# Attention batch loop peeled differently; expert weight-split helpers merged and the weight-buffer reuse wait changed

A Trainium2 kernel in raw Bass, reviewed for correctness before it was run.

## The reference

~~~python
import numpy as np
import jax
import jax.numpy as jnp
def _softmax(x, axis=-1):
    return jax.nn.softmax(x, axis=axis)
def _gelu(x):
    return jax.nn.gelu(x, approximate=True)
def _silu(x):
    return jax.nn.silu(x)
def _sigmoid(x):
    return jax.nn.sigmoid(x)
def _layernorm(x, axis=-1, eps=1e-05):
    m = jnp.mean(x, axis=axis, keepdims=True)
    v = jnp.var(x, axis=axis, keepdims=True)
    return (x - m) / jnp.sqrt(v + eps)
def _scatter_add(tgt, idx, src, axis=0):
    return tgt.at[idx].add(src)
def _segment_sum(src, seg, n):
    return jax.ops.segment_sum(src, seg, n)
kernel_name = 'mk_vit_tower_cls_d1_tok_img2048_r4_90b9dc'
def setup_inputs(seed: int=0):
    np.random.seed(seed)
    _w = jnp.asarray
    def _rec_inputs():
        import jax
        import jax.numpy as jnp
        _rk = jax.random.key(seed)
        x = -0.00178296 + 0.498989 * jax.random.normal(jax.random.fold_in(_rk, 1), (32, 256, 64, 2), jnp.float32)
        cls_tok = 0.02 * jax.random.normal(jax.random.fold_in(_rk, 5), (1, 1, 512), jnp.float32)
        return (x, cls_tok)
    x, cls_tok = _rec_inputs()
    def _L0_tok_setup():
        import jax, jax.numpy as jnp
        import numpy as np
        H, N, CCH, LLEN = (256, 64, 1, 512)
        key = jax.random.key(seed)
        k1, k2 = jax.random.split(key, 2)
        log_dt = jax.random.uniform(k1, (H,), jnp.float32, float(np.log(0.001)), float(np.log(0.1)))
        C = 0.5 * jax.random.normal(k2, (CCH, H, N, 2), jnp.float32)
        log_w_real = jnp.full((H, N), float(np.log(0.5)), jnp.float32)
        w_imag = jnp.broadcast_to(np.pi * jnp.arange(N, dtype=jnp.float32), (H, N)) + jnp.zeros((H, N), jnp.float32)
        return {'C': C, 'log_dt': log_dt, 'log_w_real': log_w_real, 'w_imag': w_imag, 'L': LLEN}
    _L0_tok_all = _L0_tok_setup()
    _L0_tok_in = {k: v for k, v in _L0_tok_all.items() if k in ('log_dt', 'log_w_real', 'w_imag')}
    del _L0_tok_all
    def _L0_attn_setup():
        import jax, jax.numpy as jnp
        import numpy as np
        EMBED_DIM = 512
        NUM_HEADS = 16
        NUM_KV_HEADS = 4
        HEAD_DIM = EMBED_DIM // NUM_HEADS
        KV_DIM = NUM_KV_HEADS * HEAD_DIM
        B, N = (2, 512)
        RMS_EPS = float(jnp.finfo(jnp.float32).eps)
        L2_EPS = 1e-12
        def _rms_norm(t):
            ms = jnp.mean(t * t, axis=-1, keepdims=True)
            return t * jax.lax.rsqrt(ms + RMS_EPS)
        key = jax.random.key(seed)
        ks = jax.random.split(key, 5)
        s = EMBED_DIM ** (-0.5)
        return {'x': jax.random.normal(ks[0], (B, N, EMBED_DIM), dtype=jnp.float32), 'Wq': jax.random.normal(ks[1], (EMBED_DIM, EMBED_DIM), dtype=jnp.float32) * s, 'Wk': jax.random.normal(ks[2], (KV_DIM, EMBED_DIM), dtype=jnp.float32) * s, 'Wv': jax.random.normal(ks[3], (KV_DIM, EMBED_DIM), dtype=jnp.float32) * s, 'Wo': jax.random.normal(ks[4], (EMBED_DIM, EMBED_DIM), dtype=jnp.float32) * s}
    _L0_attn_all = _L0_attn_setup()
    _L0_attn_in = {k: v for k, v in _L0_attn_all.items() if k in ('Wq', 'Wk', 'Wv', 'Wo')}
    del _L0_attn_all
    def _L0_ffn_setup():
        import jax, jax.numpy as jnp
        import numpy as np
        B, S, H = (1, 512, 512)
        E, K, I = (16, 4, 352)
        IS = 704
        CAP = 256
        key = jax.random.key(seed)
        ks = jax.random.split(key, 8)
        sc = 0.02
        return {'hidden_states': jax.random.normal(ks[0], (B, S, H), jnp.float32), 'gate_w': jax.random.normal(ks[1], (E, H), jnp.float32) * sc, 'w_gate': jax.random.normal(ks[2], (E, H, I), jnp.float32) * sc, 'w_up': jax.random.normal(ks[3], (E, H, I), jnp.float32) * sc, 'w_down': jax.random.normal(ks[4], (E, I, H), jnp.float32) * sc, 'sw_gate': jax.random.normal(ks[5], (H, IS), jnp.float32) * sc, 'sw_up': jax.random.normal(ks[6], (H, IS), jnp.float32) * sc, 'sw_down': jax.random.normal(ks[7], (IS, H), jnp.float32) * sc}
    _L0_ffn_all = _L0_ffn_setup()
    _L0_ffn_in = {k: v for k, v in _L0_ffn_all.items() if k in ('gate_w', 'w_gate', 'w_up', 'w_down', 'sw_gate', 'sw_up', 'sw_down')}
    del _L0_ffn_all
    return {'x': x, 'cls_tok': cls_tok, 'L0_tok_log_dt': _L0_tok_in['log_dt'], 'L0_tok_log_w_real': _L0_tok_in['log_w_real'], 'L0_tok_w_imag': _L0_tok_in['w_imag'], 'L0_attn_Wq': _L0_attn_in['Wq'], 'L0_attn_Wk': _L0_attn_in['Wk'], 'L0_attn_Wv': _L0_attn_in['Wv'], 'L0_attn_Wo': _L0_attn_in['Wo'], 'L0_ffn_gate_w': _L0_ffn_in['gate_w'], 'L0_ffn_w_gate': _L0_ffn_in['w_gate'], 'L0_ffn_w_up': _L0_ffn_in['w_up'], 'L0_ffn_w_down': _L0_ffn_in['w_down'], 'L0_ffn_sw_gate': _L0_ffn_in['sw_gate'], 'L0_ffn_sw_up': _L0_ffn_in['sw_up'], 'L0_ffn_sw_down': _L0_ffn_in['sw_down']}
def reference(x, cls_tok, L0_tok_log_dt, L0_tok_log_w_real, L0_tok_w_imag, L0_attn_Wq, L0_attn_Wk, L0_attn_Wv, L0_attn_Wo, L0_ffn_gate_w, L0_ffn_w_gate, L0_ffn_w_up, L0_ffn_w_down, L0_ffn_sw_gate, L0_ffn_sw_up, L0_ffn_sw_down):
    import jax
    import jax.numpy as jnp
    def _L0_tok_ref(C, log_dt, log_w_real, w_imag, L):
        import jax, jax.numpy as jnp
        import numpy as np
        H, N, CCH, LLEN = (256, 64, 1, 512)
        dt = jnp.exp(log_dt)
        Cc = C[..., 0] + 1j * C[..., 1]
        w = -jnp.exp(log_w_real) + 1j * w_imag
        dtA = w * dt[:, None]
        K = dtA[:, :, None] * jnp.arange(L)
        Cm = Cc * (jnp.exp(dtA) - 1.0) / w
        K = jnp.einsum('chn,hnl->chl', Cm, jnp.exp(K))
        return 2 * K.real
    def _L0_attn_ref(x, Wq, Wk, Wv, Wo):
        import jax, jax.numpy as jnp
        import numpy as np
        EMBED_DIM = 512
        NUM_HEADS = 16
        NUM_KV_HEADS = 4
        HEAD_DIM = EMBED_DIM // NUM_HEADS
        KV_DIM = NUM_KV_HEADS * HEAD_DIM
        B, N = (2, 512)
        RMS_EPS = float(jnp.finfo(jnp.float32).eps)
        L2_EPS = 1e-12
        def _rms_norm(t):
            ms = jnp.mean(t * t, axis=-1, keepdims=True)
            return t * jax.lax.rsqrt(ms + RMS_EPS)
        Bb, Nn, C = x.shape
        scale = HEAD_DIM ** (-0.5)
        rep = NUM_HEADS // NUM_KV_HEADS
        q = jnp.einsum('bnc,oc->bno', x, Wq).reshape(Bb, Nn, NUM_HEADS, HEAD_DIM).transpose(0, 2, 1, 3)
        k = jnp.einsum('bnc,oc->bno', x, Wk).reshape(Bb, Nn, NUM_KV_HEADS, HEAD_DIM).transpose(0, 2, 1, 3)
        v = jnp.einsum('bnc,oc->bno', x, Wv).reshape(Bb, Nn, NUM_KV_HEADS, HEAD_DIM).transpose(0, 2, 1, 3)
        q = _rms_norm(q)
        k = _rms_norm(k)
        k = jnp.repeat(k, rep, axis=1)
        v = jnp.repeat(v, rep, axis=1)
        attn = jnp.einsum('bhqd,bhkd->bhqk', q, k) * scale
        attn = jax.nn.softmax(attn, axis=-1)
        y = jnp.einsum('bhqk,bhkd->bhqd', attn, v)
        vn = v / jnp.maximum(jnp.linalg.norm(v, axis=-1, keepdims=True), L2_EPS)
        y = y - jnp.sum(y * vn, axis=-1, keepdims=True) * vn
        y = y.transpose(0, 2, 1, 3).reshape(Bb, Nn, C)
        return jnp.einsum('bnc,oc->bno', y, Wo)
    def _L0_ffn_ref(hidden_states, gate_w, w_gate, w_up, w_down, sw_gate, sw_up, sw_down):
        import jax, jax.numpy as jnp
        import numpy as np
        B, S, H = (1, 512, 512)
        E, K, I = (16, 4, 352)
        IS = 704
        CAP = 256
        b, s, h = hidden_states.shape
        x = hidden_states.reshape(-1, h)
        T = x.shape[0]
        scores = jax.nn.softmax(x @ gate_w.T, axis=-1)
        topk_w, topk_i = jax.lax.top_k(scores, K)
        topk_w = topk_w / (topk_w.sum(-1, keepdims=True) + 1e-20)
        flat_i = topk_i.reshape(-1)
        flat_w = topk_w.reshape(-1)
        order = jnp.argsort(flat_i)
        se = flat_i[order]
        counts = jax.ops.segment_sum(jnp.ones_like(flat_i), flat_i, num_segments=E)
        starts = jnp.cumsum(counts) - counts
        rank = jnp.arange(T * K) - starts[se]
        tok = order // K
        slot = jnp.where(rank < CAP, rank, CAP)
        buf = jnp.full((E, CAP + 1), T, dtype=jnp.int32).at[se, slot].set(tok)[:, :CAP]
        wbuf = jnp.zeros((E, CAP + 1), x.dtype).at[se, slot].set(flat_w[order])[:, :CAP]
        xpad = jnp.concatenate([x, jnp.zeros((1, h), x.dtype)], axis=0)
        xg = xpad[buf]
        gact = jax.nn.silu(jnp.einsum('ech,ehi->eci', xg, w_gate))
        mid = gact * jnp.einsum('ech,ehi->eci', xg, w_up)
        eout = jnp.einsum('eci,eih->ech', mid, w_down) * wbuf[..., None]
        y = jnp.zeros((T + 1, h), x.dtype).at[buf.reshape(-1)].add(eout.reshape(-1, h))[:T]
        shared = jax.nn.silu(x @ sw_gate) * (x @ sw_up) @ sw_down
        return (y + shared).reshape(b, s, h)
    h = _L0_tok_ref(x, L0_tok_log_dt, L0_tok_log_w_real, L0_tok_w_imag, 512)
    h = jnp.concatenate([jnp.broadcast_to(cls_tok, (h.shape[0], 1, h.shape[2])), h], axis=1)
    h = h + _L0_attn_ref(_layernorm(h, axis=-1), L0_attn_Wq, L0_attn_Wk, L0_attn_Wv, L0_attn_Wo)
    h = h + _L0_ffn_ref(_layernorm(h, axis=-1), L0_ffn_gate_w, L0_ffn_w_gate, L0_ffn_w_up, L0_ffn_w_down, L0_ffn_sw_gate, L0_ffn_sw_up, L0_ffn_sw_down)
    return h
_drawn_inputs = setup_inputs
def setup_inputs(seed=0):
    import zlib
    import numpy as np
    out = dict(_drawn_inputs(seed))
    spreads = {'L0_tok_log_w_real': (-0.6931471824645996, 0.2)}
    factors = {}
    for name, (base, spread) in spreads.items():
        noise = np.random.default_rng([zlib.crc32(name.encode()), seed]).standard_normal(out[name].shape)
        drawn = base * np.exp(spread * noise) if base else spread * noise
        out[name] = jnp.asarray(drawn.astype(out[name].dtype))
    for name, factor in factors.items():
        out[name] = (out[name] * factor).astype(out[name].dtype)
    return out
~~~

## The kernel before

This version passed the check below.

Parts that the change does not touch are left out, as marked.

~~~python
import math
from contextlib import ExitStack
import concourse.bass as bass
from concourse import mybir
F32 = mybir.dt.float32
F32R = mybir.dt.float32r
BF16 = mybir.dt.bfloat16
I32 = mybir.dt.int32
U32 = mybir.dt.uint32
ALU = mybir.AluOpType
ACT = mybir.ActivationFunctionType
AX = mybir.AxisListType
P = 128
BATCH = 32
HS = 256
NS = 64
D = 512
JW = 128
IW = D // JW
J1, J2 = 8, 16
NT = J1 + J2 + IW
TWO_PI = 2.0 * math.pi
SIN_SCALE = TWO_PI * (1.0 - 2.0 ** -22)
ROUND = 1.5 * 2.0 ** 23
# ... lines 25 to 31 left out
def zero_semaphores(nc, sems):
    with nc.Block() as block:
        @block.gpsimd
        def _(pool):
            for s in sems:
                pool.sem_clear(s)
def tokens_from_s4(nc, x, log_dt, log_w_real, w_imag, tok):
    HG = 8
    STEPS = HS // HG
    AA_DONE, FRAC_DONE = 2, 15
    with ExitStack() as ctx:
        def sb(name, shape, dt=F32):
            return ctx.enter_context(nc.sbuf_tensor(name, shape, dt))
        sems = []
        def sem(name):
            sems.append(ctx.enter_context(nc.semaphore(name)))
# ... lines 48 to 58 left out
        X, Y = tf[:, :, 0:J2], texp[:, :, 12:12 + J2]
        signs = sb("s4_signs", [P, 8])
        A = sb("s4_A", [P, HS, IW])
        B = sb("s4_B", [P, HS, IW])
# ... lines 63 to 66 left out
        G = [sb(f"s4_G{s}", [P, HG, IW, 32]) for s in range(2)]
        e1 = [sb(f"s4_e1{s}", [P, HG, J1, J2]) for s in range(2)]
        e2 = [sb(f"s4_e2{s}", [P, HG, J1, J2]) for s in range(2)]
        E = [sb(f"s4_E{s}", [P, HG, J1, J2]) for s in range(2)]
        out = [sb(f"s4_out{s}", [P, HG, JW]) for s in range(2)]
        psX = [ctx.enter_context(nc.psum_tensor(f"s4_psX{s}", [P, 2, 2, P], F32)) for s in range(2)]
        psO = [ctx.enter_context(nc.psum_tensor(f"s4_psO{s}", [P, HG, JW], F32)) for s in range(2)]
# ... lines 74 to 96 left out
        def _(sp):
# ... lines 98 to 113 left out
            load(1, 1)
            with sp.Fori(0, STEPS // 2 - 1) as it:
                for s in range(2):
                    sp.wait_ge(c_split, it * 2 + s + 1)
# ... lines 118 to 124 left out
        def _(pool):
# ... lines 126 to 131 left out
            for lo, stride, n in ((0, J2, J1), (J1, 1, J2), (J1 + J2, JW, IW)):
                step(pool.iota(mult[:, lo:lo + n], [[stride, n]], base=0, channel_multiplier=0,
                               allow_small_or_imprecise_dtypes=True))
            step(pool.memset(ident[:, :], 0.0))
            step(pool.affine_select(out=ident[:, :], in_=ident[:, :], compare_op=ALU.not_equal, fill=1.0,
# ... lines 137 to 141 left out
            pool.sem_inc(e_ready, 2)
            with pool.Fori(0, STEPS // 2) as it:
                for s in range(2):
                    at = it * 2 + s
# ... lines 146 to 151 left out
        def _(pe):
# ... lines 153 to 159 left out
            pe.sem_inc(c_turned, 2)
            with pe.Fori(0, STEPS // 2) as it:
                for s in range(2):
                    pe.wait_ge(c_split, it * 2 + s + 1)
# ... lines 164 to 168 left out
                for s in range(2):
# ... lines 170 to 173 left out
                    for h in range(HG):
                        last = pe.matmul(psO[s][:, h, :], G[s][:, h, :, :].rearrange("p i c -> p (i c)"),
                                         E[s][:, h, :, :].rearrange("p a b -> p (a b)"), start=True, stop=True)
                    last.then_inc(mm, 1)
        @block.scalar
        def _(act):
# ... lines 180 to 200 left out
            act.sem_inc(o_ready, 2)
            with act.Fori(0, STEPS // 2) as it:
                for s in range(2):
                    act.wait_ge(c_in[s], it * 64 + 64)
# ... lines 205 to 216 left out
        def _(dve):
# ... lines 218 to 294 left out
            dve.sem_inc(e_parts, 2)
            with dve.Fori(0, STEPS // 2) as it:
                for s in range(2):
                    at = it * 2 + s
# ... lines 299 to 313 left out
H, KV, HD = 16, 4, 32
R = H // KV
TOK = HS + 1
QT = HS // P
CC = D // P
QKV_W = D + 2 * KV * HD
LN_EPS = 1e-5
RMS_EPS = 2.0 ** -23
ATT_SCALE = HD ** -0.5
EXP_LN = "natural_log_exp_and_others"
def constants(nc, c):
    with ExitStack() as ctx:
        zeroed = ctx.enter_context(nc.semaphore("const_zeroed"))
        diag_zeroed = ctx.enter_context(nc.semaphore("const_diag_zeroed"))
# ... lines 328 to 344 left out
def attention_weights(nc, Wq, Wk, Wv, Wo, c):
    with ExitStack() as ctx:
        wq = ctx.enter_context(nc.sbuf_tensor("aw_wq", [P, R, D], F32))
        wk = ctx.enter_context(nc.sbuf_tensor("aw_wk", [P, D], F32))
        wv = ctx.enter_context(nc.sbuf_tensor("aw_wv", [P, D], F32))
        wo = ctx.enter_context(nc.sbuf_tensor("aw_wo", [P, CC, R, KV, HD], F32))
        ps = [ctx.enter_context(nc.psum_tensor(f"aw_ps{s}", [P, 2, 512], F32)) for s in range(2)]
        loaded = ctx.enter_context(nc.semaphore("aw_loaded"))
        turned = ctx.enter_context(nc.semaphore("aw_turned"))
        hi_done = ctx.enter_context(nc.semaphore("aw_hi"))
        lo_done = ctx.enter_context(nc.semaphore("aw_lo"))
        block = ctx.enter_context(nc.Block())
        JOBS = CC + R
# ... lines 358 to 401 left out
def attention(nc, tok, cls_tok, h1, c):
    with ExitStack() as ctx:
        def sb(name, shape, dt=F32):
            return ctx.enter_context(nc.sbuf_tensor("at_" + name, shape, dt))
        def pairs(name, shape, dt=F32):
            return [sb(f"{name}{i}", shape, dt) for i in range(2)]
        def sem(name):
            return ctx.enter_context(nc.semaphore("at_" + name))
# ... lines 410 to 443 left out
        col = sb("col", [P, 16])
        cl = sb("cl", [P, 2 * R, BATCH])
        clw = sb("clw", [P, 4, R, BATCH])
        cly = pairs("cly", [P, R, BATCH], F32R)
        clsrow = sb("clsrow", [BATCH, D])
        clsout = sb("clsout", [BATCH, D])
        S = [ctx.enter_context(nc.psum_tensor(f"at_S{i}", [P, 2, 2, HS], F32)) for i in range(2)]
        O = ctx.enter_context(nc.psum_tensor("at_O", [P, 2, HS], F32))
        G = [ctx.enter_context(nc.psum_tensor(f"at_G{i}", [P, 512], F32)) for i in range(3)]
# ... lines 453 to 473 left out
        rq_r = sem("rq_r")
        rv_r = sem("rv_r")
        q_r = sem("q_r")
        kw_r = sem("kw_r")
        ta_d = sem("ta_d")
        tb_d = sem("tb_d")
        qh_r = sem("qh_r")
        wv_r = sem("wv_r")
        kh_r = sem("kh_r")
        ql_r = sem("ql_r")
        kl_r = sem("kl_r")
        cst = sem("cst")
        sc_d = sem("sc_d")
        pc_r = sem("pc_r")
        pq_r = sem("pq_r")
        s_d = sem("s_d")
        p_r = sem("p_r")
        ps_r = sem("ps_r")
        o_d = sem("o_d")
        o_r = sem("o_r")
        oc_r = sem("oc_r")
        cl_r = sem("cl_r")
        lns = sem("lns")
        rs_r = sem("rs_r")
        m1_r = sem("m1_r")
        d_d = sem("d_d")
        t1_r = sem("t1_r")
        t2_r = sem("t2_r")
        y_r = sem("y_r")
        yh_r = sem("yh_r")
        yl_r = sem("yl_r")
        wo_d = sem("wo_d")
        ho_r = sem("ho_r")
        fin = [sem(f"fin{i}") for i in range(12)]
        block = ctx.enter_context(nc.Block())
        STK = 5 * KV
        h1r = h1.rearrange("(b t) d -> b t d", t=TOK)
        def run_stages(eng, ln, a_stage, after_cls, iteration, last, cls):
            ln(0)
            a_stage(0, 1)
            after_cls()
            ln(1)
            a_stage(1, 0)
            ln(2)
            iteration(0, 0, True, True, False)
            with eng.Fori(0, (BATCH - 4) // 2) as k:
                for j in range(2):
                    iteration(k * 2 + (j + 1), (j + 1) % 2, True, True, True)
            iteration(BATCH - 3, 1, True, True, True)
            iteration(BATCH - 2, 0, False, True, True)
            iteration(BATCH - 1, 1, False, False, True)
            last(BATCH - 1, (BATCH - 1) % 2)
            cls()
        @block.sync
        def _(sp):
            sp.dma_start(clsrow[:, :], cls_tok.rearrange("a b d -> (a b) d").to_broadcast([BATCH, D])).then_inc(cls_in, 16)
            def ln(a):
                for t in range(QT):
                    if isinstance(a, int) and a == 0:
                        src = cls_tok.rearrange("a b d -> (a b) d").to_broadcast([P, D])
                    else:
                        sp.wait_ge(xn_r, a * 2 + (t - 1))
                        src = tok[a - 1, P * t:P * t + P, :] if isinstance(a, int) else \
                            tok[bass.ds(a - 1, 1), P * t:P * t + P, :].rearrange("a p d -> (a p) d")
                    sp.dma_start(xt[t][:, :], src).then_inc(x_in[t], 16)
            def stack(a):
                sp.wait_ge(ql_r, a * 2 + 2)
                sp.wait_ge(kl_r, a * 2 + 2)
                if not (isinstance(a, int) and a == 1):
                    sp.wait_ge(s_d, a * 8 - 8)
                for g in range(KV):
                    gs = slice(HD * g, HD * g + HD)
                    sp.dma_start(st[0:HD, g, :, :].bitcast(F32), qkh[gs, :, :].bitcast(F32)).then_inc(st_in, 16)
                    sp.dma_start(st[HD:2 * HD, g, 0:R, :].bitcast(F32), qkh[gs, 0:R, :].bitcast(F32)).then_inc(st_in, 16)
                    sp.dma_start(st[HD:2 * HD, g, R, :].bitcast(F32), qkl[gs, R, :].bitcast(F32)).then_inc(st_in, 16)
                    sp.dma_start(st[2 * HD:3 * HD, g, 0:R, :].bitcast(F32), qkl[gs, 0:R, :].bitcast(F32)).then_inc(st_in, 16)
                    sp.dma_start(st[2 * HD:3 * HD, g, R, :].bitcast(F32), qkh[gs, R, :].bitcast(F32)).then_inc(st_in, 16)
            def a_stage(a, pa):
                if a > 0:
                    stack(a)
            def load_res(c):
                for t in range(QT):
                    if not (isinstance(c, int) and c == 0):
                        sp.wait_ge(ho_r, c * 2 + (t - 1))
                    src = tok[c, P * t:P * t + P, :] if isinstance(c, int) else \
                        tok[bass.ds(c, 1), P * t:P * t + P, :].rearrange("a p d -> (a p) d")
                    sp.dma_start(res[t][:, :], src).then_inc(res_in[t], 16)
            def store(c, t):
                sp.wait_ge(ho_r, c * 2 + (t + 1))
                dst = h1r[c, 1 + P * t:1 + P * t + P, :] if isinstance(c, int) else \
                    h1r[bass.ds(c, 1), 1 + P * t:1 + P * t + P, :].rearrange("a p d -> (a p) d")
                sp.dma_start(dst, ho[t][:, :]).then_inc(h_out[t], 16)
            def iteration(n, p, has_ln, has_a, has_c):
# ... lines 567 to 578 left out
            def cls():
# ... lines 580 to 582 left out
                for t in range(QT):
                    sp.wait_ge(h_out[t], 16 * BATCH)
            run_stages(sp, ln, a_stage, lambda: None, iteration, last, cls)
        @block.tensor
        def _(pe):
# ... lines 588 to 639 left out
            def after_cls():
                pe.wait_ge(cst, 3)
                mm(S[0][:, 0, 0, 0:R], diag[:, :], col[:, 0:R], True, True).then_inc(fin[0], 1)
            def cls_scores(b):
                pe.wait_ge(kl_r, b * 2 + 4)
# ... lines 645 to 658 left out
            def scores(b, r):
                if r == 0:
                    pe.wait_ge(st_in, b * (16 * STK) + 16 * STK)
                for u in range(2):
# ... lines 663 to 666 left out
                    for j in range(2):
                        g = 2 * u + j
                        for kt in range(2):
                            last = mm(S[u][:, j, kt, :], st[:, g, R, P * kt:P * kt + P], st[:, g, r, :], True, True)
                    last.then_inc(s_d, 1)
            def values(b, r, p):
# ... lines 673 to 680 left out
                for g in range(KV):
                    gs = slice(HD * g, HD * g + HD)
                    last = mm(O[gs, 1, :], ones[:, :], ps[r % 2][:, g, :], True, True)
                last.then_inc(o_d, 1)
            def v_part(c, n):
                pe.wait_ge(m1_r, c + 1)
                pe.wait_ge(kl_r, n * 2 + 4 if n is not None else 2 * BATCH + 2)
                if not (isinstance(c, int) and c == 0):
                    pe.wait_ge(t1_r, c * 2)
                    pe.wait_ge(ho_r, c * 2)
                for i in range(2):
                    mm(G[i][:, :], diag[:, :], m1[:, 2 * i:2 * i + 2, :].rearrange("p r q -> p (r q)"),
                       True, True).then_inc(d_d, 1)
            def output(c, t, a):
                pe.wait_ge(yl_r, c + 1)
                if a is not None:
                    pe.wait_ge(kw_r if t == 0 else kl_r, a * 2 + 1)
                else:
                    pe.wait_ge(ql_r, 2 * BATCH + 2)
                    pe.wait_ge(t1_r, c * 2 + 2)
                    if t == 0:
# ... lines 702 to 740 left out
            def cls():
                pe.wait_ge(fin[5], 1)
                pe.wait_ge(ho_r, 2 * BATCH)
                mm(G[0][:, 0:R * BATCH], diag[:, :], clw[:, 2, :, :].rearrange("p r b -> p (r b)"), True, True)\
                    .then_inc(fin[6], 1)
                pe.wait_ge(fin[9], 1)
                for r in range(R):
                    for i, (yp, ww) in enumerate(((cly[0], "wo_h"), (cly[1], "wo_h"), (cly[0], "wo_l"))):
                        last = mm(G[1][0:BATCH, :], yp[:, r, :], c_[ww][:, r, :],
                                  r == 0 and i == 0, r == R - 1 and i == 2)
                last.then_inc(fin[11], 1)
# ... lines 752 to 883 left out
        def _(dve):
            def ln_stats(a):
# ... lines 886 to 888 left out
                for t in range(QT):
                    dve.wait_ge(stats, a * 2 + (t + 1))
                    dve.nop(nofuse=True)
                    dve.bn_aggr(stat[t][:, 6:8], stat[t][:, 0:6]).then_inc(aggr, 1)
            def ln_apply(a):
# ... lines 894 to 1029 left out
            def cls():
                dve.wait_ge(cl_r, BATCH)
                n4 = [P, R, BATCH]
                dve.tensor_tensor(clw[:, 0, :, :], cl[:, 0:R, :], bc(col[:, 10:10 + R], n4, [2]), ALU.add).then_inc(fin[2], 1)
                dve.tensor_tensor(clw[:, 1, :, :], cl[:, R:2 * R, :], bc(col[:, R:2 * R], n4, [2]), ALU.add).then_inc(fin[3], 1)
                dve.wait_ge(fin[2], 1)
                dve.tensor_scalar(clw[:, 2, :, :], clw[:, 0, :, :], col[:, 8:9], None, ALU.mult, ALU.bypass).then_inc(fin[5], 1)
                dve.wait_ge(fin[6], 1)
                dve.scalar_tensor_tensor(out=clw[:, 3, :, :], in0=G[0][:, 0:R * BATCH].rearrange("p (r b) -> p r b", r=R),
                                         scalar=col[:, 9:10], in1=clw[:, 0, :, :], op0=ALU.mult, op1=ALU.subtract).then_inc(fin[2], 1)
                dve.wait_ge(fin[2], 2)
# ... lines 1041 to 1046 left out
                dve.wait_ge(cls_in, 16)
                dve.tensor_tensor(clsout[:, :], G[1][0:BATCH, :], clsrow[:, :], ALU.add).then_inc(fin[10], 1)
            run_stages(dve, ln, a_stage, after_cls, iteration, last, cls)
T = BATCH * TOK
E = 16
TOPK = 4
CAP = 256
SLOTS = E * CAP
PAD = P
IS = 704
IC = IS // P
REST = IS - IC * P
NK = IC + 1
TB = 4
BT = TB * P
BLOCKS = T // BT
TAIL = T - BLOCKS * BT
SILU = "silu_and_others"
FAR = 65536.0
def split_weights(nc, name, jobs):
    with ExitStack() as ctx:
        raw = [ctx.enter_context(nc.sbuf_tensor(f"{name}_raw{i}", list(hi.shape), F32)) for i, (_, hi, _) in enumerate(jobs)]
        loaded = [ctx.enter_context(nc.semaphore(f"{name}_loaded{i}")) for i in range(len(jobs))]
        hi_done = ctx.enter_context(nc.semaphore(name + "_hi"))
# ... lines 1071 to 1085 left out
def shared_ffn_and_routing(nc, h1, gate_w, sw_gate, sw_up, sw_down, xn_all, table, out):
    with ExitStack() as ctx:
        def sb(name, shape, dt=F32):
            return ctx.enter_context(nc.sbuf_tensor("ff_" + name, shape, dt))
        def pairs(name, shape, dt=F32):
            return [sb(f"{name}{i}", shape, dt) for i in range(2)]
        def sem(name):
            return ctx.enter_context(nc.semaphore("ff_" + name))
# ... lines 1094 to 1122 left out
        L = sb("L", [P, TB, E])
# ... lines 1124 to 1138 left out
        TP = [ctx.enter_context(nc.psum_tensor(f"ff_T{i}", [P, 512], F32)) for i in range(2)]
        GU = [[ctx.enter_context(nc.psum_tensor(f"ff_GU{i}{j}", [P, 512], F32)) for j in range(2)] for i in range(2)]
        DN = [ctx.enter_context(nc.psum_tensor(f"ff_D{i}", [P, 512], F32)) for i in range(2)]
        with ExitStack() as setup:
            s_pool = setup.enter_context(nc.semaphore("fs_pool"))
            s_dve = setup.enter_context(nc.semaphore("fs_dve"))
            s_in = setup.enter_context(nc.semaphore("fs_in"))
            s_pe = setup.enter_context(nc.semaphore("fs_pe"))
            s_act = setup.enter_context(nc.semaphore("fs_act"))
            s_out = setup.enter_context(nc.semaphore("fs_out"))
# ... lines 1149 to 1161 left out
            def _(pool):
                pool.iota(iota_e[:, :], [[1, E]], base=0, channel_multiplier=0, allow_small_or_imprecise_dtypes=True)
                pool.iota(tok_id[:, :], [[P, TB]], base=0, channel_multiplier=1, allow_small_or_imprecise_dtypes=True)
                pool.iota(empty[:, :, 0], [[1, SLOTS // P]], base=0, channel_multiplier=SLOTS // P).then_inc(s_pool, 1)
                pool.memset(ident[:, :], 0.0)
# ... lines 1167 to 1204 left out
        split_weights(nc, "fw", [
            (sw_gate.rearrange("(c p) i -> p c i", p=P), wgu[0][:, :, 0:IS], wgu[1][:, :, 0:IS]),
            (sw_up.rearrange("(c p) i -> p c i", p=P), wgu[0][:, :, IS:2 * IS], wgu[1][:, :, IS:2 * IS]),
            (sw_down[0:IC * P, :].rearrange("(c p) d -> p c d", p=P), wd[0][:, :, :], wd[1][:, :, :])])
        h_in = [sem(f"h_in{p}") for p in range(2)]
        stored = [sem(f"stored{p}") for p in range(2)]
# ... lines 1211 to 1234 left out
        ml_r = sem("ml_r")
        dn_d = sem("dn_d")
        res_r = sem("res_r")
        block = ctx.enter_context(nc.Block())
        RT = 20
# ... lines 1240 to 1243 left out
        def width(n):
            return tiles_of(n) * rows_of(n)
        def blocks(eng, iteration):
            iteration(0, 0, 0)
            with eng.Fori(0, (BLOCKS - 4) // 2) as k:
                iteration(k * 2 + 1, 1, k)
                iteration(k * 2 + 2, 0, k + 1)
# ... lines 1251 to 1282 left out
        def _(pool):
            def iteration(n, p, h):
                pool.wait_ge(slot_r, n + 1)
                pool.nop(nofuse=True)
                for t in range(tiles_of(n)):
                    for k in range(TOPK):
# ... lines 1289 to 1296 left out
        def _(pe):
# ... lines 1298 to 1321 left out
            def up(n, k):
# ... lines 1323 to 1328 left out
                for o, cs in jobs:
                    m = cs.stop - cs.start
                    for cc in range(CC):
                        for i, (ww, xx) in enumerate(((0, xh), (0, xl), (1, xh))):
                            last = mm(o[0:m, 0:w], wgu[ww][:, cc, cs], xx[:, cc, 0:w],
                                      cc == 0 and i == 0, cc == CC - 1 and i == 2)
                last.then_inc(gu_d, 1)
            def turn_logits(n):
                r = rows_of(n)
                pe.wait_ge(lt_r, n + 1)
                pe.nop(nofuse=True)
                for t in range(tiles_of(n)):
                    last = pe.transpose(TP[1][0:r, 2 * E * t:2 * E * t + 2 * E], lt[:, r * t:r * t + r], ident[0:2 * E, 0:2 * E])
                last.then_inc(lg_d, 1)
            def counts(n):
                r, nt = rows_of(n), tiles_of(n)
                pe.wait_ge(M_r, n + 1)
                o = TP[1][0:r, 128:128 + 5 * E].rearrange("p (t e) -> p t e", e=E)
                mm(o[:, 0:nt, :], before[0:r, 0:r], chosen[0:r, 0:nt, :], True, nt == 1)
                for t in range(1, nt):
                    mm(o[:, t:nt, :], ones[0:r, 0:r], chosen[0:r, 0:nt - t, :], False, t == nt - 1)
# ... lines 1350 to 1353 left out
            def down(n):
                r = rows_of(n)
                pe.wait_ge(ml_r, n * NK + NK)
                for t in range(tiles_of(n)):
                    if not (is0(n) and t < 2):
                        pe.wait_ge(res_r, n * 4 + (t - 1))
                    ts = slice(r * t, r * t + r)
                    passes = [(m[:, k, ts], ww[:, k, :]) for k in range(IC) for m, ww in ((mh, wd[0]), (ml, wd[0]), (mh, wd[1]))]
                    passes += [(mh[:, IC, ts], wdr[0][:, :]), (mh[:, IC, ts], wdr[1][:, :])]
                    for i, (a, b) in enumerate(passes):
                        last = mm(DN[t % 2][0:r, :], a, b, i == 0, i == len(passes) - 1)
                    last.then_inc(dn_d, 1)
            def iteration(n, p, h):
                gate(n)
# ... lines 1368 to 1380 left out
        def _(act):
# ... lines 1382 to 1399 left out
            def m_hi(n, k):
                w, m = width(n), (P if k < IC else REST)
                act.wait_ge(mf_r, n * NK + (k + 1))
                if k == 0 and not is0(n):
                    act.wait_ge(dn_d, n * 4)
                act.activation(mh[0:m, k, 0:w], mf[k % 2][0:m, 0:w], ACT.Copy).then_inc(mh_r, 1)
            def iteration(n, p, h):
# ... lines 1407 to 1432 left out
        def _(dve):
            def stats(n, p, h):
# ... lines 1435 to 1441 left out
                dve.wait_ge(st_r, n + 1)
                dve.nop(nofuse=True)
                for t in range(nt):
                    last = dve.bn_aggr(mv[0:r, t, :], stat[0:r, t, :])
# ... lines 1446 to 1473 left out
            def residual(n, p):
                r = rows_of(n)
                for t in range(tiles_of(n)):
                    dve.wait_ge(dn_d, n * 4 + (t + 1))
                    dve.tensor_tensor(hb[p][0:r, t, :], DN[t % 2][0:r, :], hb[p][0:r, t, :], ALU.add).then_inc(res_r, 1)
            class Steps:
# ... lines 1480 to 1492 left out
            def choose(n):
# ... lines 1494 to 1497 left out
                step(n, dve.tensor_tensor(ex[0:r, 0:nt, :], ex[0:r, 0:nt, :], bc(den[0:r, 0:nt], [r, nt, E], [2]), ALU.mult))
                dve.nop(nofuse=True)
                for t in range(nt):
                    last = dve.max(top[0:r, t, :], ex[0:r, t, :])
                step(n, last)
                dve.nop(nofuse=True)
                for t in range(nt):
                    last = dve.max_index(topi[0:r, t, :], top[0:r, t, :], ex[0:r, t, :])
                step(n, last)
                step(n, dve.tensor_copy(idx[0:r, 0:nt, :], topi[0:r, 0:nt, 0:TOPK]))
                step(n, dve.tensor_tensor(oh[0:r, 0:nt, :, :], bc(idx[0:r, 0:nt, :], [r, nt, TOPK, E], [3]),
                                          iota_e[0:r, :].unsqueeze(1).unsqueeze(1).to_broadcast([r, nt, TOPK, E]), ALU.is_equal))
                with nc.allow_low_precision(reason="zeros and ones"):
                    dve.tensor_reduce(chosen[0:r, 0:nt, :], oh[0:r, 0:nt, :, :].rearrange("p t k e -> p t e k"),
                                      AX.X, ALU.add).then_inc(M_r, 1)
# ... lines 1513 to 1563 left out
EI = 352
EK = 3
EROWS = [P, P, EI - 2 * P]
ST = CAP // P
def experts(nc, xn_all, table, w_gate, w_up, w_down, out):
    with ExitStack() as ctx:
        def sb(name, shape, dt=F32):
            return ctx.enter_context(nc.sbuf_tensor("ex_" + name, shape, dt))
        def pairs(name, shape, dt=F32):
            return [sb(f"{name}{i}", shape, dt) for i in range(2)]
        def sem(name):
            return ctx.enter_context(nc.semaphore("ex_" + name))
        ident = sb("ident", [P, P])
        raw_gu = pairs("raw_gu", [P, CC, 2, EI])
        raw_d = pairs("raw_d", [P, EK, D])
        wgu = [pairs(f"wgu{p}", [P, CC, 2, EI], F32R) for p in range(2)]
        wd = [pairs(f"wd{p}", [P, EK, D], F32R) for p in range(2)]
        gi = pairs("gi", [P, ST, 2], I32)
        si = pairs("si", [P, ST, 2], I32)
        xg = pairs("xg", [P, ST, D])
        xh = sb("xh", [P, CC, CAP], F32R)
        xl = sb("xl", [P, CC, CAP], F32R)
# ... lines 1586 to 1590 left out
        TP = [ctx.enter_context(nc.psum_tensor(f"ex_T{i}", [P, 512], F32)) for i in range(2)]
        GU = [ctx.enter_context(nc.psum_tensor(f"ex_GU{i}", [P, 2, CAP], F32)) for i in range(EK)]
        DN = [ctx.enter_context(nc.psum_tensor(f"ex_D{i}", [P, 512], F32)) for i in range(2)]
# ... lines 1594 to 1608 left out
        ml_r = sem("ml_r")
        dn_d = sem("dn_d")
        y_r = sem("y_r")
        added = sem("added")
        block = ctx.enter_context(nc.Block())
        def is_(e, *values):
            return isinstance(e, int) and e in values
        def each_expert(eng, iteration):
            iteration(0, 0, 0)
            with eng.Fori(0, (E - 4) // 2) as k:
                iteration(k * 2 + 1, 1, k)
                iteration(k * 2 + 2, 0, k + 1)
# ... lines 1621 to 1623 left out
        def _(sp):
            def at(t, e):
                return t[e] if isinstance(e, int) else t[bass.ds(e, 1)].rearrange("a x y -> (a x) y")
            def weights(e, p):
                if not is_(e, 0, 1):
                    sp.wait_ge(wl_r, e * EK - EK)
                for i, w in enumerate((w_gate, w_up)):
                    sp.dma_start(raw_gu[p][:, :, i, :], at(w, e).rearrange("(c p) i -> p c i", p=P)).then_inc(w_in[i][p], 16)
                sp.dma_start(raw_d[p][:, 0:2, :], at(w_down, e)[0:2 * P, :].rearrange("(c p) d -> p c d", p=P)).then_inc(w_in[2][p], 16)
                sp.dma_start(raw_d[p][0:EROWS[2], 2, :], at(w_down, e)[2 * P:EI, :]).then_inc(w_in[2][p], 16)
            tabs = table.rearrange("(e t p) w -> e p t w", t=ST, p=P)
            def slots_of(e):
                return tabs[e] if isinstance(e, int) else tabs[bass.ds(e, 1)].rearrange("a p t w -> (a p) t w")
            def iteration(e, p, h):
# ... lines 1638 to 1642 left out
                if not is_(e, E - 2, E - 1):
                    sp.wait_ge(added, e * (16 * ST) + 16 * ST)
                    sp.dma_start(si[p][:, :, :], slots_of(e + 2)).then_inc(si_in[p], 16)
            for e in range(2):
# ... lines 1647 to 1654 left out
        def _(pool):
            def gather(e, p, h):
                pool.wait_ge(gi_in[p], h * 16 + 16)
                if not is_(e, 0, 1):
                    pool.wait_ge(xT_d, e * ST - ST)
                pool.nop(nofuse=True)
                for t in range(ST):
                    pool.indirect_dma_start(out=xg[p][:, t, :], out_offset=None, in_=xn_all[:, :],
                                            in_offset=bass.IndirectOffsetOnAxis(ap=gi[p][:, t, 0:1].bitcast(U32), axis=0))\
                        .then_inc(xg_in[p], 16)
            def scatter(e, p, h):
                pool.wait_ge(si_in[p], h * 16 + 16)
                for t in range(ST):
                    pool.wait_ge(y_r, e * ST + (t + 1))
                    if not (is_(e, 0) and t == 0):
                        pool.wait_ge(added, e * (16 * ST) + 16 * t)
                    pool.nop(nofuse=True)
                    pool.indirect_dma_start(out=out[:, :], out_offset=bass.IndirectOffsetOnAxis(ap=si[p][:, t, 0:1].bitcast(U32), axis=0),
                                            in_=ye[t][:, :], in_offset=None, compute_op=ALU.add).then_inc(added, 16)
# ... lines 1674 to 1683 left out
            each_expert(pool, iteration)
            pool.wait_ge(added, 16 * ST * E)
        @block.tensor
        def _(pe):
            def mm(o, a, b, start, stop):
                return pe.matmul(o, a, b, start=start, stop=stop)
            def turn(e, p, h):
                pe.wait_ge(xg_in[p], h * 32 + 32)
                for t in range(ST):
                    if not is_(e, 0):
                        pe.wait_ge(xl_r, e * ST + (t - 1))
                    for cc in range(CC):
                        last = pe.transpose(TP[t][:, P * cc:P * cc + P], xg[p][:, t, P * cc:P * cc + P], ident[:, :])
                    last.then_inc(xT_d, 1)
            def up(e, p, k):
                m = EROWS[k]
                if not is_(e, 0):
                    pe.wait_ge(mf_r, e * EK + (k - 2))
                for j in range(2):
                    for cc in range(CC):
                        for i, (w, x) in enumerate(((0, xh), (0, xl), (1, xh))):
                            last = mm(GU[k][0:m, j, :], wgu[p][w][:, cc, j, P * k:P * k + m], x[:, cc, :],
                                      cc == 0 and i == 0, cc == CC - 1 and i == 2)
                last.then_inc(gu_d, 1)
            def down(e, p):
                pe.wait_ge(ml_r, e * EK + EK)
                pe.wait_ge(wl_r, e * EK + EK)
                for t in range(ST):
                    if not is_(e, 0):
                        pe.wait_ge(y_r, e * ST + (t - 1))
                    for k in range(EK):
                        m = EROWS[k]
                        for i, (a, w) in enumerate(((mh, 0), (ml, 0), (mh, 1))):
                            last = mm(DN[t][:, :], a[0:m, k, P * t:P * t + P], wd[p][w][0:m, k, :],
                                      k == 0 and i == 0, k == EK - 1 and i == 2)
                    last.then_inc(dn_d, 1)
            def iteration(e, p, h):
                pe.wait_ge(xl_r, e * ST + ST)
                pe.wait_ge(wl_r, e * EK + 2)
                for k in range(EK):
                    up(e, p, k)
                if not is_(e, E - 1):
                    turn(e + 1, 1 - p, h + p)
                down(e, p)
            pe.wait_ge(ident_r, 1)
            turn(0, 0, 0)
            each_expert(pe, iteration)
        def weight_part(e, p, i):
            if i < 2:
                return raw_gu[p][:, :, i, :], wgu[p][0][:, :, i, :], wgu[p][1][:, :, i, :]
            return raw_d[p][:, :, :], wd[p][0][:, :, :], wd[p][1][:, :, :]
        def weight_pieces(p, i):
            if i < 2:
                return [weight_part(None, p, i)]
            return [(raw_d[p][:, 0:2, :], wd[p][0][:, 0:2, :], wd[p][1][:, 0:2, :]),
                    (raw_d[p][0:EROWS[2], 2, :], wd[p][0][0:EROWS[2], 2, :], wd[p][1][0:EROWS[2], 2, :])]
        @block.scalar
        def _(act):
            act.preload_act_table_set(SILU)
            def split_hi(e, p, h, i):
                act.wait_ge(w_in[i][p], h * 16 + 16 if i < 2 else h * 32 + 32)
                if not is_(e, 0, 1) and i == 0:
                    act.wait_ge(dn_d, e * ST - 2 * ST)
                for raw, hi, lo in weight_pieces(p, i):
                    last = act.activation(hi, raw, ACT.Copy)
                last.then_inc(wh_r, 1)
            def x_hi(e):
                for t in range(ST):
                    act.wait_ge(xT_d, e * ST + (t + 1))
                    act.activation(xh[:, :, P * t:P * t + P], TP[t][:, :].rearrange("p (c q) -> p c q", c=CC), ACT.Copy)\
                        .then_inc(xh_r, 1)
            def silu(e, k):
                m = EROWS[k]
                act.wait_ge(gu_d, e * EK + (k + 1))
                act.activation(sg[0:m, k, :], GU[k][0:m, 0, :], ACT.Silu).then_inc(sg_r, 1)
            def m_hi(e, k):
                m = EROWS[k]
                act.wait_ge(mf_r, e * EK + (k + 1))
                if not is_(e, 0) and k == 0:
                    act.wait_ge(dn_d, e * ST)
                act.activation(mh[0:m, k, :], mf[0:m, k, :], ACT.Copy).then_inc(mh_r, 1)
            def weigh(e, p, h):
                act.wait_ge(si_in[p], h * 16 + 16)
                for t in range(ST):
                    act.wait_ge(dn_d, e * ST + (t + 1))
                    if not is_(e, 0):
                        act.wait_ge(added, e * (16 * ST) + 16 * (t - 1))
                    act.activation(ye[t][:, :], DN[t][:, :], ACT.Copy, scale=si[p][:, t, 1:2].bitcast(F32)).then_inc(y_r, 1)
            def iteration(e, p, h):
                more = not is_(e, E - 1)
                silu(e, 0)
                if more:
                    split_hi(e + 1, 1 - p, h + p, 0)
                silu(e, 1)
                m_hi(e, 0)
                if more:
                    split_hi(e + 1, 1 - p, h + p, 1)
                silu(e, 2)
                m_hi(e, 1)
                m_hi(e, 2)
                if more:
                    x_hi(e + 1)
                    split_hi(e + 1, 1 - p, h + p, 2)
                weigh(e, p, h)
            split_hi(0, 0, 0, 0)
            x_hi(0)
            split_hi(0, 0, 0, 1)
            split_hi(0, 0, 0, 2)
            each_expert(act, iteration)
        @block.vector
        def _(dve):
# ... lines 1795 to 1799 left out
            def x_lo(e):
                for t in range(ST):
                    cs = slice(P * t, P * t + P)
                    dve.wait_ge(xh_r, e * ST + (t + 1))
                    dve.tensor_tensor(xl[:, :, cs], TP[t][:, :].rearrange("p (c q) -> p c q", c=CC), xh[:, :, cs].bitcast(F32),
                                      ALU.subtract).then_inc(xl_r, 1)
# ... lines 1806 to 1833 left out
def tower(nc, x, cls_tok, log_dt, log_w_real, w_imag, Wq, Wk, Wv, Wo, gate_w, w_gate, w_up, w_down,
          sw_gate, sw_up, sw_down, out):
    tok = nc.dram_tensor("tok", [BATCH, HS, D], F32).ap()
    h1 = nc.dram_tensor("h1", [T, D], F32).ap()
    xn_all = nc.dram_tensor("xn_all", [T + PAD, D], F32).ap()
    table = nc.dram_tensor("table", [SLOTS, 2], I32).ap()
    tokens_from_s4(nc, x, log_dt, log_w_real, w_imag, tok)
    with ExitStack() as ctx:
        c = {}
        for name, shape, dt in (("ident", [P, P], F32), ("diag", [P, P], F32), ("ones", [P, HD], F32), ("eps", [P, 2], F32),
                                ("wqkv_h", [P, CC, QKV_W], F32R), ("wqkv_l", [P, CC, QKV_W], F32R),
                                ("wo_h", [P, R, D], F32R), ("wo_l", [P, R, D], F32R)):
            c[name] = ctx.enter_context(nc.sbuf_tensor(name, shape, dt))
# ... lines 1847 to 1851 left out
INPUTS = ["x", "cls_tok", "L0_tok_log_dt", "L0_tok_log_w_real", "L0_tok_w_imag", "L0_attn_Wq", "L0_attn_Wk", "L0_attn_Wv",
          "L0_attn_Wo", "L0_ffn_gate_w", "L0_ffn_w_gate", "L0_ffn_w_up", "L0_ffn_w_down", "L0_ffn_sw_gate",
          "L0_ffn_sw_up", "L0_ffn_sw_down"]
def kernel(**inputs):
    import numpy as np
    import concourse.bacc as bacc
    from concourse.bass_utils import run_bass_kernel_spmd
    nc = bacc.Bacc("TRN2", target_bir_lowering=False, num_devices=1)
    arrays, args = {}, []
    for name in INPUTS:
        a = np.ascontiguousarray(inputs[name])
        arrays["in_" + name] = a
        args.append(nc.dram_tensor("in_" + name, a.shape, mybir.dt.from_np(a.dtype), kind="ExternalInput").ap())
    out = nc.dram_tensor("out", [T + PAD, D], F32, kind="ExternalOutput").ap()
    tower(nc, *args, out)
    r = run_bass_kernel_spmd(nc, [arrays], core_ids=[0])
    return r.results[0]["out"][:T].reshape(BATCH, TOK, D)
~~~

## The change

The attention pipeline issues its first iteration that has an output stage as straight code, so the first-use branches keyed on a Python integer `c == 0` apply to it. The rolled loop then starts on an even iteration, and one more iteration is unrolled behind it. In the expert stage, `weight_part` is folded into `weight_pieces`. The scalar engine's wait before overwriting a pair of split weights now names the down projection of the expert that last used that pair.

~~~diff
--- before.py
+++ after.py
@@ -515,11 +515,13 @@
             ln(1)
             a_stage(1, 0)
             ln(2)
             iteration(0, 0, True, True, False)
-            with eng.Fori(0, (BATCH - 4) // 2) as k:
+            iteration(1, 1, True, True, True)
+            with eng.Fori(0, (BATCH - 6) // 2) as k:
                 for j in range(2):
-                    iteration(k * 2 + (j + 1), (j + 1) % 2, True, True, True)
+                    iteration(k * 2 + (j + 2), j, True, True, True)
+            iteration(BATCH - 4, 0, True, True, True)
             iteration(BATCH - 3, 1, True, True, True)
             iteration(BATCH - 2, 0, False, True, True)
             iteration(BATCH - 1, 1, False, False, True)
             last(BATCH - 1, (BATCH - 1) % 2)
@@ -1727,24 +1729,20 @@
                 down(e, p)
             pe.wait_ge(ident_r, 1)
             turn(0, 0, 0)
             each_expert(pe, iteration)
-        def weight_part(e, p, i):
-            if i < 2:
-                return raw_gu[p][:, :, i, :], wgu[p][0][:, :, i, :], wgu[p][1][:, :, i, :]
-            return raw_d[p][:, :, :], wd[p][0][:, :, :], wd[p][1][:, :, :]
         def weight_pieces(p, i):
             if i < 2:
-                return [weight_part(None, p, i)]
+                return [(raw_gu[p][:, :, i, :], wgu[p][0][:, :, i, :], wgu[p][1][:, :, i, :])]
             return [(raw_d[p][:, 0:2, :], wd[p][0][:, 0:2, :], wd[p][1][:, 0:2, :]),
                     (raw_d[p][0:EROWS[2], 2, :], wd[p][0][0:EROWS[2], 2, :], wd[p][1][0:EROWS[2], 2, :])]
         @block.scalar
         def _(act):
             act.preload_act_table_set(SILU)
             def split_hi(e, p, h, i):
                 act.wait_ge(w_in[i][p], h * 16 + 16 if i < 2 else h * 32 + 32)
                 if not is_(e, 0, 1) and i == 0:
-                    act.wait_ge(dn_d, e * ST - 2 * ST)
+                    act.wait_ge(dn_d, e * ST - ST)
                 for raw, hi, lo in weight_pieces(p, i):
                     last = act.activation(hi, raw, ACT.Copy)
                 last.then_inc(wh_r, 1)
             def x_hi(e):
~~~

## The check

The check is the build for the chip, then a run in the instruction-level simulator with its race detector on. The run must end, and the outputs must be finite and agree with the reference within bounds. The ways it can end:

A. it passes
B. a data race: two accesses to the same memory (SBUF, PSUM or DRAM) that nothing orders, a PSUM bank conflict among them
C. a semaphore race: a wait that different increments can meet, or an increment or clear that is not ordered with a wait and can change what the wait sees
D. deadlock or hang: instructions wait on each other for ever, whether the build finds the cycle, the simulator stops, or the run times out
E. NaN or inf turns up in an output or on the way
F. wrong values: finite, but they differ from the reference by more than the check allows
G. a read of memory that was never written or still holds another tile's data, or an access out of bounds
H. the build refuses the kernel: no space, an operand or instruction that the hardware rules do not allow, or a check of the builder such as low-precision accumulation
I. the chip stops the program with an error

## The review, before the run

**Iteration coverage in `run_stages`.** BATCH is 32.
- Before: 0, then `k*2 + (j+1)` for 14 trips (1 to 28), then 29, 30, 31.
- After: 0, 1, then `k*2 + (j + 2)` for `(32-6)//2 = 13` trips (2 to 27), then 28, 29, 30, 31. Each index occurs once and in order.
- Parity: the loop passes `j`, so even n gets 0 and odd n gets 1. The peeled calls pass 1 for n=1 and 0 for n=28. All equal n % 2, as before.
- The flags for 1 and 28 are `True, True, True`, what the loop gave them. Every engine that calls `run_stages` takes the same sequence, so per-engine increment totals do not move.

**Integer branches that are now live.** If the output stage works on batch n-1, as the flags and `last(BATCH - 1, ...)` suggest, n=1 brings c=0 as a Python int. Previously it was a register expression. The visible guards behave as follows:
- `load_res`: called with c=0 as a Python int it skips `ho_r >= c*2 + (t-1)`, which would be -1 and 0; it takes n itself, so that call was already made in iteration 0. Neither would order anything.
- `v_part`: skips `t1_r >= 0` and `ho_r >= 0`. The real guards, `m1_r >= c + 1` and `kl_r >= n*2 + 4`, remain.
- `store`: waits `ho_r >= t+1` and writes `h1r[0, 1+P*t:...]`, the same rows as the dynamic slice.
- `stack`: only `a == 1` is special, and that still comes from `a_stage(1, 0)`.

**Addresses.** If `ln` runs three ahead, as the prologue implies, the loop's largest `tok` index is 27+2=29, and peeled 28 and 29 reach 30 and 31. All are below 32.

**Expert wait `dn_d >= e*ST - ST`.** Expert e uses pair p = e % 2, last read by expert e-2. `down(e-2)` brings `dn_d` to (e-2)*2+2 = 2e-2, exactly the new value. The old value, 2e-4, named expert e-3. The old code was still ordered, because ACT had passed `weigh(e-2)` and PE had finished matmuls of e-1.

**Deadlock on that wait.** In `iteration(e)` ACT calls `split_hi(e+1, ...)`, which waits for `dn_d >= 2e`. In the preceding iteration `weigh(e-1)` already waited for (e-1)*2+2 = 2e. The new wait is always met on arrival.
- e=1: needs 2, and `weigh(0)` waited for 2.
- e=14: needs 28, and `weigh(13)` waited for 28.
- Experts 0 and 1 skip it through `is_(e, 0, 1)`.
- PE's `down(e-1)` precedes `up(e, ...)` and depends on nothing from `split_hi(e+1)`, so there is no cycle.

**Other writers and readers of the pair.** Parts 1 and 2 of `split_hi` follow part 0 in ACT order, and the same `dn_d` value covers all of the old matmuls. The Trainium skill page "TensorE: Matmul & The Clock Gate" says matmuls complete in program order, so the increment on the last `down` matmul covers the earlier `up` reads too. Only PE increments `dn_d`, so the wait has one source.

**Helper merge.** For i<2 the inlined tuple has the same three access patterns. For i=2 the pieces are unchanged and still avoid rows 96 to 127 of chunk 2, which the loads never write. A leftover call to `weight_part` in the hidden DVE split would be a NameError. That is unlikely, since its i=2 form would read those unwritten rows and the earlier version passed.

**Space and numerics.** No tile, bank, dtype or arithmetic changes. Code grows by two unrolled iterations per engine.

**Least trusted place.** The hidden `c == 0` or `n == 1` guards in the ACT and DVE attention code, which may run as integers for the first time. One that skipped a wait with a positive value could race at batch 0. All visible guards skip only values of zero or less.

Chances: A 92, B 3, C 1, D 1, E 0.5, F 1, G 0.5, H 1, I 0.

Forecast: A

## The result

The version passed the check.

## Which parts matter

Each of these was run through the same check:

- the change without its part at lines 519 to 521 (from `with eng.Fori(0, (BATCH - 4) // 2) as k:`) of the kernel before: passed the check
- the change without its part at lines 1731 to 1737 (from `def weight_part(e, p, i):`) of the kernel before: passed the check
- the change without its part at lines 1746 to 1746 (from `act.wait_ge(dn_d, e * ST - 2 * ST)`) of the kernel before: passed the check

## Why

**Loop coverage.** `BATCH` is 32. The new sequence is 0, 1, then `k * 2 + (j + 2)` for (32-6)//2 = 13 trips, which gives 2 to 27, then 28, 29, 30 and 31. Every index occurs once and in order, with the same flags as before. The buffer argument `j` equals n % 2 in the loop, because the loop now starts on an even index. The peeled calls pass 1 for n=1 and 0 for n=28. Semaphore totals per engine are therefore unchanged, and later waits such as `pe.wait_ge(ho_r, 2 * BATCH)` still see the values they name.

Two small slips would have broken this (neither was run). Keeping (BATCH-4)//2 trips from the new start would run 28 and 29 twice, so increments would no longer match the waits. Keeping `(j + 1) % 2` beside `j + 2` would swap the buffer argument against the batch on every trip.

**Integer branches at the first output stage.** The flags and `last(BATCH - 1, ...)` suggest that iteration n outputs batch n-1, so n=1 now brings a Python 0 where a register expression stood. In the printed code, the guards on `c == 0` drop only waits that ordered nothing. `load_res` drops `ho_r` at -1 and 0 when called with a Python 0, which iteration 0 already did before the change. `v_part` drops `t1_r` and `ho_r` at 0. The waits that do order something stay: `pe.wait_ge(m1_r, c + 1)` and, in `store`, `sp.wait_ge(ho_r, c * 2 + (t + 1))`. A guard that dropped a positive value could have let a buffer be overwritten early, unless another wait covered it.

**The weight pair.** `split_hi(e, ...)` writes the pair that expert e-2 used. On the tensor engine `down(e-2)` comes after `up(e-2)`, and its last increment brings `dn_d` to (e-2)*2 + 2 = 2e-2. That is the new wait, `e * ST - ST`. The old value, 2e-4, named the end of expert e-3.

The old wait was nevertheless safe. The scalar engine calls `split_hi(e)` inside iteration e-1. In iteration e-2 it had run `weigh`, whose `act.wait_ge(dn_d, e * ST + (t + 1))` reaches (e-2)*2 + 2 at t=1. So the scalar engine had already waited for 2e-2. The new wait is met on arrival and cannot add a cycle.

One step further, `e * ST`, would very likely hang (not run). In iteration e-1 on the scalar engine, `split_hi(e)` stands before `m_hi(e-1, ...)`. On the tensor engine `down(e-1)` waits for `ml_r` and reads `mh`, which `m_hi(e-1, ...)` writes. The scalar engine would wait at `split_hi` for `down(e-1)`, which in turn waits for an `m_hi` later in the scalar engine's own order.

**The helper merge.** For i < 2 the inlined tuple holds the same three access patterns. For i = 2 the two pieces are unchanged and still stop at `EROWS[2]` = 96 rows of the last chunk. The full version built and passed, so nothing that runs still calls `weight_part`.

**What the runs decide.** The full change passed, and so did each version without one of its three parts. No part is needed to make the others safe, and with the old wait value the other two parts still pass. That agrees with both values being covered by `weigh`.

**Not settled.** The left-out attention code of the scalar and vector engines may hold integer guards of its own. The pass shows that they did no harm in this run, but not what they are. No run removed the `dn_d` wait entirely, so its redundancy rests on reading the code.

## On a chip

A simulator pass does not show the timing of the real engines or of the longer unrolled code; nothing shown settles that. The weight-pair ordering needs the increment on a later matmul to mean that the reads of the earlier matmuls are over, and the Trainium skill's page "TensorE: Matmul & The Clock Gate" supports this by stating that matmuls finish in program order.

## The review in hindsight

The forecast was right. The deciding step was working out `dn_d` on both sides: 2e-2 from `down(e-2)` against the value that `weigh` had already waited for. This showed that the new wait names the right expert and is always met on arrival. The enumeration of indices 0 to 31 closed the loop change, and the list of dropped waits with values of zero or less closed the visible integer branches.

One supporting sentence is right but brief: "The old code was still ordered, because ACT had passed `weigh(e-2)` and PE had finished matmuls of e-1". When `split_hi(e)` runs part 0, the scalar engine has passed `silu(e-1, 0)` of that iteration, which shows one `up` chunk of expert e-1 finished, not all its matmuls. One chunk is enough: expert e-1 reads the other pair, and `up(e-1, 0)` follows `down(e-2)` on the tensor engine, so this half orders the overwrite as well, just as `weigh(e-2)` does by itself.

## What to carry to other kernels

When a rolled loop is peeled, list every index with its buffer parity. Then find each branch that tests for a Python integer, since a value that was a register may now take it, and check that any wait it skips had a value of zero or less, is covered by another wait, or guards an access that is skipped with it.

When a semaphore threshold is changed, compute which instruction brings the count to the new value. Then see whether an earlier wait on the same engine already covers it, and whether that instruction depends on something the waiter issues later.
